# A change to a kernel

A Trainium2 kernel in raw Bass. Each change is traced through the code before it is run; then its result is given, and at the end why.

## The inputs

From the reference program:

~~~python
kernel_name = 'mk_macaron_d1_jaxref_r8_d968ab'
_drawn_inputs = setup_inputs
def setup_inputs(seed: int=0):
    np.random.seed(seed)
    _w = jnp.asarray
    def _L0_attn_setup():
        import jax, jax.numpy as jnp
        import numpy as np
        D_MODEL = 128
        N_HEADS = 4
        N_KV_HEADS = 2
        HEAD_DIM = D_MODEL // N_HEADS
        N_REP = N_HEADS // N_KV_HEADS
        EPS_RMS = 1e-06
        EPS_NORM = 1e-12
        def _rmsnorm(x, w):
            var = jnp.mean(jnp.square(x), axis=-1, keepdims=True)
            return x * jax.lax.rsqrt(var + EPS_RMS) * w
        def _l2norm(x):
            n = jnp.sqrt(jnp.sum(jnp.square(x), axis=-1, keepdims=True))
            return x / jnp.maximum(n, EPS_NORM)
        key = jax.random.key(seed)
        ks = jax.random.split(key, 8)
        B, L = (2, 512)
        s = 0.02
        return {'x': jax.random.normal(ks[0], (B, L, D_MODEL), dtype=jnp.float32), 'norm_w': jnp.ones((D_MODEL,), dtype=jnp.float32), 'Wq': jax.random.normal(ks[1], (D_MODEL, N_HEADS * HEAD_DIM), dtype=jnp.float32) * s, 'Wk': jax.random.normal(ks[2], (D_MODEL, N_KV_HEADS * HEAD_DIM), dtype=jnp.float32) * s, 'Wv': jax.random.normal(ks[3], (D_MODEL, N_KV_HEADS * HEAD_DIM), dtype=jnp.float32) * s, 'Wo': jax.random.normal(ks[4], (N_HEADS * HEAD_DIM, D_MODEL), dtype=jnp.float32) * s, 'gate': jnp.asarray(0.1, dtype=jnp.float32), 'log_temperature': jnp.asarray(np.log(10.0), dtype=jnp.float32)}
    _L0_attn_in = _L0_attn_setup()
    def _L0_ffn_setup():
        import jax, jax.numpy as jnp
        import numpy as np
        DIM = 128
        HIDDEN = 384
        SCALE = 1.0 / 127.0
        def _dequant(w_int, dtype):
            return w_int.astype(dtype) * jnp.asarray(SCALE, dtype)
        key = jax.random.key(seed)
        k_x, k_g, k_u, k_d = jax.random.split(key, 4)
        x = jax.random.normal(k_x, (4, 256, DIM), dtype=jnp.float32)
        w_gate = jax.random.randint(k_g, (HIDDEN, DIM), -127, 128, dtype=jnp.int32)
        w_up = jax.random.randint(k_u, (HIDDEN, DIM), -127, 128, dtype=jnp.int32)
        w_down = jax.random.randint(k_d, (DIM, HIDDEN), -127, 128, dtype=jnp.int32)
        return {'x': x, 'w_gate': w_gate, 'w_up': w_up, 'w_down': w_down}
    _L0_ffn_in = _L0_ffn_setup()
    _d = {'L0_attn_x': _L0_attn_in['x'], 'L0_attn_norm_w': _L0_attn_in['norm_w'], 'L0_attn_Wq': _L0_attn_in['Wq'], 'L0_attn_Wk': _L0_attn_in['Wk'], 'L0_attn_Wv': _L0_attn_in['Wv'], 'L0_attn_Wo': _L0_attn_in['Wo'], 'L0_attn_gate': _L0_attn_in['gate'], 'L0_attn_log_temperature': _L0_attn_in['log_temperature'], 'L0_ffn_w_gate': _L0_ffn_in['w_gate'], 'L0_ffn_w_up': _L0_ffn_in['w_up'], 'L0_ffn_w_down': _L0_ffn_in['w_down']}
    _x0 = _d['L0_attn_x']
    _d['L0_attn_x'] = jax.random.normal(jax.random.fold_in(jax.random.key(seed), 1), (8, 1024, 128), dtype=_x0.dtype)
    del _x0
    return _d
def setup_inputs(seed=0):
    import zlib
    import numpy as np
    out = dict(_drawn_inputs(seed))
    spreads = {'L0_attn_norm_w': (1.0, 0.6)}
    factors = {'L0_attn_Wq': 64.0, 'L0_attn_Wk': 64.0, 'L0_attn_Wv': 64.0, 'L0_attn_Wo': 64.0}
    for name, (base, spread) in spreads.items():
        noise = np.random.default_rng([zlib.crc32(name.encode()), seed]).standard_normal(out[name].shape)
        drawn = base * np.exp(spread * noise) if base else spread * noise
        out[name] = jnp.asarray(drawn.astype(out[name].dtype))
    for name, factor in factors.items():
        out[name] = (out[name] * factor).astype(out[name].dtype)
    return out
~~~

## The kernel

This version passes the check below. Parts that the changes do not touch are left out, as marked.

~~~python
import concourse.bass as bass
from concourse import mybir
from contextlib import ExitStack
dt = mybir.dt
ALU = mybir.AluOpType
ACT = mybir.ActivationFunctionType
AXX = mybir.AxisListType.X
def macaron_kernel(nc, x, norm_w, wq, wk, wv, wo, gate, log_temp, w_gate, w_up, w_down, out):
    f32, f16, bf16, i32 = dt.float32, dt.float16, dt.bfloat16, dt.int32
    P = 128
    B, L, D = x.shape
    HID = w_gate.shape[0]
    NJ = HID // P
    DQ, DK = wq.shape[1], wk.shape[1]
    HD = 32
    NH, NKV = DQ // HD, DK // HD
    NQK = NH + NKV
    TPC = 4
    CH = TPC * P
    NT = B * L // P
    NC = NT // TPC
    TPB = L // P
    QCS = L // CH
    LN_EPS, RMS_EPS, L2_MIN = 1e-5, 1e-6, 1e-12
    QSCALE = 64.0
# ... lines 26 to 29 left out
    with ctx:
        def sb(name, shape, d=f32):
            return ctx.enter_context(nc.sbuf_tensor(name, shape, d))
        def sem(name):
            return ctx.enter_context(nc.semaphore(name))
        X = sb("X", [P, NT, D])
        ident16 = sb("ident16", [P, P], f16)
        ident32 = sb("ident32", [P, P])
        causal = sb("causal", [P, P], bf16)
        ones32 = sb("ones32", [P, HD])
# ... lines 40 to 49 left out
        NQKV = DQ + 2 * DK
# ... lines 51 to 53 left out
        pw = sb("pw", [P, 4])
        ipw = sb("ipw", [P, 4])
        lomax = sb("lomax", [P, 1])
        lo1 = sb("lo1", [1, 1])
        loflag = sb("loflag", [1, 1], i32)
# ... lines 59 to 66 stand in the diff
        lt_t = sb("lt_t", [P, 1])
        bns = sb("bns", [P, TPC, 6])
        MV = [sb(f"MV{i}", [P, TPC, 2]) for i in range(2)]
        RS = [sb(f"RS{i}", [P, TPC]) for i in range(2)]
        XN = sb("XN", [P, TPC, P])
        XS = [sb(f"XS{i}", [P, 2, TPC, P], f16) for i in range(2)]
        XT = [sb(f"XT{i}", [P, 2, CH], f16) for i in range(2)]
        SG = [sb(f"SG{i}", [P, CH]) for i in range(2)]
        H = [sb(f"H{i}", [P, CH]) for i in range(2)]
        HH = [sb(f"HH{i}", [P, NJ, CH], f16) for i in range(2)]
        HL = [sb(f"HL{i}", [P, NJ, CH], f16) for i in range(2)]
        rv = sb("rv", [P, TPC])
        RMS = sb("RMS", [P, TPC])
# ... lines 80 to 94 stand in the diff
        bank = [ctx.enter_context(nc.psum_tensor(f"bank{i}", [P, 2, CH], f32)) for i in range(4)]
        GU = bank[0:2]
# ... lines 97 to 104 stand in the diff
            "w", "wo_in", "one", "wready", "wprep", "wt", "wpe", "kact", "const")]
        (s_stat, s_rstd, s_xn, s_xh, s_xl, s_xp, s_xt, s_gu, s_silu, s_h, s_hh, s_hl, s_dn,
# ... lines 107 to 116 stand in the diff
                step(i, i)
            with eng.Fori(0, (n - head - tail) // 2) as it:
                for u in range(2):
                    step(head + u, it * 2 + (head + u))
            for i in range(n - tail, n):
                step(i, i)
        def tiles(c):
            return X[:, bass.ds(c * TPC, TPC), :] if not isinstance(c, int) else \
                X[:, c * TPC:(c + 1) * TPC, :]
# ... lines 126 to 129 left out
        def ffn_dve(e, ph):
            def stats(k, c):
                if ph == 0:
                    e.wait_ge(s_xin[k % 2], (c - k % 2) * 8 + 16)
                g = c + NC * ph
                if k >= 1 or ph:
                    e.wait_ge(s_stat, 2 * g)
                for t in range(TPC):
                    i = e.bn_stats(bns[:, t, :], tile(c, t))
                i.then_inc(s_stat, 1)
            def aggregate(k, c):
                for t in range(TPC):
                    i = e.bn_aggr(MV[k % 2][:, t, :], bns[:, t, :])
                i.then_inc(s_stat, 1)
            def normalise(k, c):
                g = c + NC * ph
                e.wait_ge(s_rstd, 2 * g + 2)
                if k >= 1 or ph:
                    e.wait_ge(s_xh, g)
                    e.wait_ge(s_xl, g)
                for t in range(TPC):
                    i = e.tensor_scalar(XN[:, t, :], tile(c, t), MV[k % 2][:, t, 0:1],
                                        RS[k % 2][:, t:t + 1], ALU.subtract, ALU.mult)
                i.then_inc(s_xn, 1)
            def xt_out(k, c):
                e.wait_ge(s_xp, c + NC * ph + 1)
                e.tensor_copy(XT[k % 2][:, :, :], XP).then_inc(s_xt, 1)
            def hidden(k, c, j):
                n = (c + NC * ph) * NJ + j
                q = (k * NJ + j) % 2
                e.wait_ge(s_silu, n + 1)
                if (k * NJ + j) >= 2 or ph:
                    e.wait_ge(s_hh, n - 1)
                    e.wait_ge(s_hl, n - 1)
                e.scalar_tensor_tensor(H[q][:, :], SG[q][:, :], k_isilu[:, 0:1], GU[q][:, 1, :],
                                       ALU.mult, ALU.mult).then_inc(s_h, 1)
            def residual(k, c):
                e.wait_ge(s_dn, c + NC * ph + 1)
# ... lines 168 to 195 stand in the diff
                g = c + NC * ph
                e.wait_ge(s_stat, 2 * g + 2)
                if k >= 2 or ph:
                    e.wait_ge(s_xn, g - 1)
                e.tensor_tensor(RS[k % 2][:, :], MV[k % 2][:, :, 1], eps_ln[:, :], ALU.add)\
                    .then_inc(s_rstd, 1)
                e.wait_ge(s_rstd, 2 * g + 1)
                e.tensor_tensor(RS[k % 2][:, :], RS[k % 2][:, :], nhalf[:, 0:TPC], ALU.pow)\
                    .then_inc(s_rstd, 1)
            def x_lo(k, c):
                e.wait_ge(s_xh, c + NC * ph + 1)
                e.tensor_tensor(XS[k % 2][:, 1, :, :], XN[:, :, :], XS[k % 2][:, 0, :, :],
                                ALU.subtract).then_inc(s_xl, 1)
            def h_lo(k, c, j):
                n = (c + NC * ph) * NJ + j
                e.wait_ge(s_hh, n + 1)
# ... lines 212 to 228 stand in the diff
                e.wait_ge(s_xn, g + 1)
                if k >= 2 or ph:
                    e.wait_ge(s_xp, g - 1)
                e.activation(XS[k % 2][:, 0, :, :], XN[:, :, :], ACT.Copy).then_inc(s_xh, 1)
# ... lines 233 to 240 left out
            def h_hi(k, c, j):
                n = (c + NC * ph) * NJ + j
                e.wait_ge(s_h, n + 1)
                if j == 0 and (k >= 2 or ph):
                    e.wait_ge(s_dn, c + NC * ph - 1)
# ... lines 246 to 262 stand in the diff
                e.wait_ge(s_xl, g + 1)
                if k >= 1 or ph:
# ... lines 265 to 270 left out
            def gate_up(k, c, j):
                n = (c + NC * ph) * NJ + j
                q = (k * NJ + j) % 2
                if j == 0:
                    e.wait_ge(s_xt, c + NC * ph + 1)
# ... lines 276 to 283 left out
            def down(k, c):
# ... lines 285 to 288 left out
                for t in range(TPC):
                    passes = [(hp, wp, j) for hp, wp in [(0, 0), (1, 0)] + [(0, 1)] * low
                              for j in range(NJ)]
                    for a, (hp, wp, j) in enumerate(passes):
                        i = e.matmul(DN[k % 2][:, t, :],
                                     (HH, HL)[hp][k % 2][:, j, t * P:(t + 1) * P],
                                     WT[:, wp, 2 * NJ + j, :], start=a == 0,
# ... lines 296 to 327 stand in the diff
        def att_pe(e):
            def scores(k, b, g, hp):
                qc, i = groups[g]
                n = width(g)
                q0 = (qc + 1) * CH - n
# ... lines 333 to 338 stand in the diff
                    i_ = e.matmul(o, KT[k % 2][:, hp, i * P:(i + 1) * P],
                                  QT[k % 2][:, 2 * hp + h, q0:q0 + n], start=True, stop=True)
                if diag:
                    for h in range(2):
                        i_ = e.matmul(SP_[hp][:, h, 0:P], ident16[:, :], causal[:, :], start=False,
                                      stop=True, skip_group_check=True)
                i_.then_inc(a_s, 1)
            def weigh(k, b, g):
                qc, i = groups[g]
                n = width(g)
# ... lines 349 to 404 stand in the diff
                for g in range(NG):
                    if g + 1 < NG:
                        scores(k, b, g + 1, 0)
                        scores(k, b, g + 1, 1)
                    elif k + 1 < B:
# ... lines 410 to 423 stand in the diff
                G = b * NG + g
                for hp in range(2):
                    e.wait_ge(a_s, 2 * G + hp + 1)
                    if hp == 0 and k * NG + g >= 2:
# ... lines 428 to 479 stand in the diff
                e.wait_ge(a_stat, 2 * m + 2)
                if not first:
                    e.wait_ge(a_xn, m)
                    e.wait_ge(a_y, m)
                e.tensor_tensor(rv[:, :], MV[0][:, :, 1], eps_ln[:, :], ALU.add).then_inc(a_coef, 1)
                e.wait_ge(a_coef, 5 * m + 1)
                e.tensor_tensor(RMS[:, :], rv[:, :], eps_rms[:, :], ALU.mult).then_inc(a_coef, 1)
                e.wait_ge(a_coef, 5 * m + 2)
                e.tensor_tensor(RMS[:, :], RMS[:, :], MV[0][:, :, 1], ALU.add)
                e.tensor_tensor(rv[:, :], rv[:, :], nhalf[:, 0:TPC], ALU.pow).then_inc(a_coef, 1)
                e.wait_ge(a_coef, 5 * m + 3)
# ... lines 491 to 537 stand in the diff
            def stats(m, c, first=False):
                if not first:
                    e.wait_ge(a_coef, 5 * m)
                    e.wait_ge(a_stat, 2 * m)
# ... lines 542 to 548 stand in the diff
            def normalise(m, c, first=False):
                e.wait_ge(a_rstd, m + 1)
                if not first:
                    e.wait_ge(a_xl, m)
                for t in range(TPC):
# ... lines 554 to 662 stand in the diff
        def _(e):
            e.dma_start(X[:, 0:TPC, :], xt[:, 0:TPC, :]).then_inc(s_xin[0], 16)
# ... lines 665 to 674 left out
            for c in range(NC):
                e.wait_ge(s_res, NC + c + 1)
                e.dma_start(ot[:, c * TPC:(c + 1) * TPC, :], X[:, c * TPC:(c + 1) * TPC, :])\
                    .then_inc(s_out, 16)
            e.wait_ge(s_out, NC * 16)
        @block.gpsimd
        def _(e):
# ... lines 682 to 689 left out
            e.memset(ST[:, :, :, 3, :], 0.0).then_inc(s_const, 1)
# ... lines 691 to 701 left out
        def _(e):
            e.dma_start(qkvo[:, 0:DQ], wq).then_inc(s_wo_in, 16)
# ... lines 704 to 716 left out
        def _(e):
            n = [0]
            def link(i):
                n[0] += 1
                i.then_inc(s_one, 1)
                e.wait_ge(s_one, n[0])
# ... lines 723 to 738 left out
            e.tensor_scalar(m4[:, 3:4], m4[:, 2:3], 2.0, None, ALU.mult).then_inc(s_wprep, 1)
# ... lines 740 to 755 left out
            for r in range(3):
                e.wait_ge(s_wpe, 4 + r)
                lo, hi = 8 * r, min(8 * r + 8, 6 * NJ)
                src = bank[2 + r // 2][:, r % 2, :].bitcast(f16).rearrange("p (j n) -> p j n", n=P)
# ... lines 760 to 763 left out
            link(e.tensor_tensor(QKVO[:, 1, :], qkvo[:, :], QKVO[:, 0, :], ALU.subtract))
            link(e.tensor_scalar(k_silu[:, :], pw[:, 0:1], 1.0 / 127.0, None, ALU.mult))
            link(e.reciprocal(k_isilu[:, :], k_silu[:, :]))
# ... lines 767 to 774 stand in the diff
                .then_inc(s_wready, 1)
            e.wait_ge(s_const, 2)
# ... lines 777 to 780 left out
        def _(e):
# ... lines 782 to 799 left out
            def ffn(ph):
                with e.If(low > 0):
                    ffn_pe(e, ph, 1)
                with e.Else():
                    ffn_pe(e, ph, 0)
# ... lines 805 to 811 stand in the diff
def kernel(**inputs):
    import numpy as _np
# ... lines 814 to 829 left out
~~~

## The check

Each version is built for the chip and then run in the instruction-level simulator with its race detector on. The run must end, and the outputs must be finite and agree with the reference within bounds. A version can fail by a data race, a semaphore race, a deadlock, NaN or inf, wrong values, a read of memory that it has not written, or a refusal by the build. The simulator fills memory that was never written with NaN and refuses most reads of bytes that still belong to an earlier tile. The race detector takes semaphore waits and drains, with what follows from them, as order. Queue order serves between TensorE's matmuls and transposes, except in the row-tile case below; on another engine it does not order a compute instruction's write after an earlier compute instruction's read, whatever the distance. It also counts as data races, when nothing orders them, two engines on one PSUM bank and 32-partition quadrant, reads included; two matmuls from different row tiles of one tiling mode into one bank and quadrant; and two Pool instructions in which different Q7 cores both read or both write the same 16 partitions, the cores being counted from each operand's start partition. A wait on an engine's compute instruction covers its earlier compute instructions. Most reads of SBUF or PSUM bytes last written under another tensor's name are refused, padding included.

## Change 1, to the kernel above

~~~diff
--- before.py
+++ after.py
@@ -59,8 +59,7 @@
         k_silu = sb("k_silu", [P, 1])
         k_isilu = sb("k_isilu", [P, 1])
         k_ffn = sb("k_ffn", [P, 1])
-        k_p2 = sb("k_p2", [P, 1])
-        k_p64 = sb("k_p64", [P, 1])
+        k_lim = sb("k_lim", [P, 1])
         k_exp = sb("k_exp", [P, 1])
         k_wo = sb("k_wo", [P, 1])
         gate_t = sb("gate_t", [P, 1])
@@ -80,15 +79,17 @@
         A1 = sb("A1", [P, TPC])
         B1 = sb("B1", [P, TPC])
         SQ = sb("SQ", [P, TPC, NQK * HD])
-        SS = sb("SS", [P, TPC, NQK])
-        R = sb("R", [P, TPC, NQK])
+        SS = [sb(f"SS{i}", [P, TPC, NQK]) for i in range(2)]
+        R = [sb(f"R{i}", [P, TPC, NQK]) for i in range(2)]
         QN = sb("QN", [P, TPC, NQK, HD])
         ST = sb("ST", [P, TPC, NQK, 4, HD], f16)
         QT = [sb(f"QT{i}", [P, NH, L], f16) for i in range(2)]
         KT = [sb(f"KT{i}", [P, NKV, L], f16) for i in range(2)]
-        V = [sb(f"V{i}", [P, TPB, DK]) for i in range(2)]
+        V = [sb(f"V{i}", [P, TPB, NQKV]) for i in range(2)]
         PT = [sb(f"PT{i}", [P, NH, CH]) for i in range(2)]
+        PVS = sb("PVS", [P, 2, CH])
         RD = sb("RD", [P, CH])
+        bridge = sb("bridge", [P, 1])
         ON = sb("ON", [P, CH])
         OH = sb("OH", [P, CH], f16)
         OL = sb("OL", [P, CH], f16)
@@ -97,8 +98,7 @@
         XP = bank[2][:, 0, :].bitcast(f16).rearrange("p (s n) -> p s n", s=2)
         DN = [bank[3][:, i, :].rearrange("p (t d) -> p t d", t=TPC) for i in range(2)]
         SP_ = bank[0:2]
-        PV = bank[2][:, 0, :]
-        DEN = bank[2][:, 1, :]
+        PVD = bank[2][:, :, :]
         MB = [bank[3][:, i, :] for i in range(2)]
         s_xin = [sem(f"s_xin{i}") for i in range(2)]
         (s_w, s_wo_in, s_one, s_wready, s_wprep, s_wt, s_wpe, s_kact, s_const) = [sem("s_" + n) for n in (
@@ -107,10 +107,10 @@
          s_res, s_out) = [sem("s_" + n) for n in (
             "stat", "rstd", "xn", "xh", "xl", "xp", "xt", "gu", "silu", "h", "hh", "hl", "dn",
             "res", "out")]
-        (a_stat, a_rstd, a_coef, a_xn, a_y, a_xh, a_xl, a_sq, a_ss, a_r, a_hi, a_lo, a_full,
-         a_free, a_s, a_exp, a_pv, a_on, a_oh, a_ol) = [sem("a_" + n) for n in (
-            "stat", "rstd", "coef", "xn", "y", "xh", "xl", "sq", "ss", "r", "hi", "lo",
-            "full", "free", "s", "exp", "pv", "on", "oh", "ol")]
+        (a_stat, a_rstd, a_coef, a_xn, a_y, a_xh, a_xl, a_sq, a_ss, a_r, a_qn, a_hi, a_h2, a_lo, a_full,
+         a_free, a_cp, a_s, a_exp, a_pv, a_pvc, a_rd, a_on, a_oh, a_ol) = [sem("a_" + n) for n in (
+            "stat", "rstd", "coef", "xn", "y", "xh", "xl", "sq", "ss", "r", "qn", "hi", "h2", "lo",
+            "full", "free", "cp", "s", "exp", "pv", "pvc", "rd", "on", "oh", "ol")]
         block = ctx.enter_context(nc.Block())
         def drive(eng, step, n, head, tail):
             for i in range(head):
@@ -168,28 +168,31 @@
                 e.scalar_tensor_tensor(tiles(c), DN[k % 2], k_ffn[:, 0:1], tiles(c),
                                        ALU.mult, ALU.add).then_inc(s_res, 1)
             def step(k, c):
+                if k >= 2:
+                    residual(k - 2, c - 2)
+                if k + 2 < NC:
+                    normalise(k + 2, c + 2)
+                hidden(k, c, 0)
+                hidden(k, c, 1)
+                if k + 3 < NC:
+                    stats(k + 3, c + 3)
                 if k + 1 < NC:
                     xt_out(k + 1, c + 1)
-                hidden(k, c, 0)
-                if k + 2 < NC:
-                    stats(k + 2, c + 2)
-                    e.wait_ge(s_stat, 2 * (c + 2 + NC * ph) + 1)
-                hidden(k, c, 1)
-                if k + 2 < NC:
-                    aggregate(k + 2, c + 2)
+                if k + 3 < NC:
+                    e.wait_ge(s_stat, 2 * (c + 3 + NC * ph) + 1)
                 hidden(k, c, 2)
-                if k + 2 < NC:
-                    normalise(k + 2, c + 2)
-                if k >= 1:
-                    residual(k - 1, c - 1)
-            for c in range(2):
+                if k + 3 < NC:
+                    aggregate(k + 3, c + 3)
+            for c in range(3):
                 stats(c, c)
                 e.wait_ge(s_stat, 2 * (c + NC * ph) + 1)
                 aggregate(c, c)
-                normalise(c, c)
+                if c < 2:
+                    normalise(c, c)
                 if c == 0:
                     xt_out(0, 0)
-            drive(e, step, NC, 2, 2)
+            drive(e, step, NC, 3, 3)
+            residual(NC - 2, NC - 2)
             residual(NC - 1, NC - 1)
         def ffn_pool(e, ph):
             def rstd(k, c):
@@ -212,17 +215,20 @@
                 e.tensor_tensor(HL[k % 2][:, j, :], H[(k * NJ + j) % 2][:, :], HH[k % 2][:, j, :],
                                 ALU.subtract).then_inc(s_hl, 1)
             def step(k, c):
+                if k >= 1:
+                    h_lo(k - 1, c - 1, 2)
                 if k + 2 < NC:
-                    rstd(k + 2, c + 2)
+                    x_lo(k + 2, c + 2)
                 h_lo(k, c, 0)
                 h_lo(k, c, 1)
-                if k + 2 < NC:
-                    x_lo(k + 2, c + 2)
-                h_lo(k, c, 2)
-            for c in range(2):
+                if k + 3 < NC:
+                    rstd(k + 3, c + 3)
+            for c in range(3):
                 rstd(c, c)
-                x_lo(c, c)
-            drive(e, step, NC, 2, 2)
+                if c < 2:
+                    x_lo(c, c)
+            drive(e, step, NC, 3, 3)
+            h_lo(NC - 1, NC - 1, 2)
         def ffn_act(e, ph):
             def x_hi(k, c):
                 g = c + NC * ph
@@ -246,17 +252,19 @@
                 e.activation(HH[k % 2][:, j, :], H[(k * NJ + j) % 2][:, :], ACT.Copy)\
                     .then_inc(s_hh, 1)
             def step(k, c):
+                if k >= 1:
+                    h_hi(k - 1, c - 1, 2)
                 silu(k, c, 0)
+                if k + 2 < NC:
+                    x_hi(k + 2, c + 2)
                 silu(k, c, 1)
                 h_hi(k, c, 0)
                 silu(k, c, 2)
                 h_hi(k, c, 1)
-                if k + 2 < NC:
-                    x_hi(k + 2, c + 2)
-                h_hi(k, c, 2)
             for c in range(2):
                 x_hi(c, c)
-            drive(e, step, NC, 2, 2)
+            drive(e, step, NC, 3, 3)
+            h_hi(NC - 1, NC - 1, 2)
         def ffn_pe(e, ph, low):
             def x_t(k, c):
                 g = c + NC * ph
@@ -296,32 +304,45 @@
                                      stop=a == len(passes) - 1)
                 i.then_inc(s_dn, 1)
             def step(k, c):
-                if k + 1 < NC:
-                    x_t(k + 1, c + 1)
                 for j in range(NJ):
                     gate_up(k, c, j)
+                    if j == 1 and k + 1 < NC:
+                        x_t(k + 1, c + 1)
                 if k >= 1:
                     down(k - 1, c - 1)
             x_t(0, 0)
-            drive(e, step, NC, 2, 2)
+            drive(e, step, NC, 3, 3)
             down(NC - 1, NC - 1)
         groups = [(qc, i) for qc in range(QCS) for i in range(TPC * (qc + 1))]
         NG = len(groups)
-        USES = {1: [("wo", 1)], 2: [("x", 0)], 3: [("qkv", 0, 0), ("qkv", 0, 1)],
-                5: [("t", 0, 0), ("t", 0, 1)], 6: [("t", 0, 2), ("wo", 0)], 7: [("x", 1)],
-                8: [("qkv", 1, 0), ("qkv", 1, 1)], 10: [("t", 1, 0), ("t", 1, 1)],
-                11: [("t", 1, 2)]}
-        order = [u for g in sorted(USES) for u in USES[g]]
-        NU = len(order)
-        assert NU % 2 == 0
-        FIRST = [u for u in order if u[0] != "wo"]
-        BASE = len(FIRST) - 1
-        LAST = [("wo", 1), ("wo", 0)]
-        def misc(b, u, k=0):
-            if b is None:
-                return FIRST.index(u) % 2, FIRST.index(u)
-            q = (LAST if k == B - 1 else order).index(u)
-            return (BASE + q) % 2, b * NU + BASE + q
+        G0 = TPC
+        USES = {2: [("x", 0)], 3: [("qkv", 0, 0), ("qkv", 0, 1), ("x", 1)],
+                4: [("qkv", 1, 0), ("qkv", 1, 1)], 5: [("wo", 1)],
+                7: [("t", 0, 0), ("t", 0, 1)], 8: [("t", 0, 2), ("wo", 0)],
+                10: [("t", 1, 0), ("t", 1, 1)], 11: [("t", 1, 2)]}
+        FIRST = [("x", 0), ("qkv", 0, 0), ("qkv", 0, 1), ("x", 1), ("qkv", 1, 0), ("qkv", 1, 1)] + \
+                [("t", h, j) for h in range(2) for j in range(3)]
+        def uses_in(k, g):
+            return [u for u in USES.get(g, [])
+                    if not (u[0] != "wo" and k == B - 1) and not (u == ("wo", 1) and k == 0)]
+        seq = [(None, u) for u in FIRST] + [(k, u) for k in range(B) for g in range(NG)
+                                            for u in uses_in(k, g)] + [(B, ("wo", 1))]
+        reads = {a_cp: 0, a_free: 0}
+        USE = {}
+        for n, (k, u) in enumerate(seq):
+            s = a_cp if u[0] == "qkv" else a_free
+            reads[s] += 1
+            USE[k, u] = (n, s, reads[s])
+        PER = {a_cp: 4, a_free: 10, a_full: 14}
+        def at_batch(s, k, b, v):
+            return v if k is None or isinstance(b, int) else v + (b - k) * PER[s]
+        def await_full(e, k, b, u):
+            n = USE[k, u][0]
+            e.wait_ge(a_full, at_batch(a_full, k, b, n + 1))
+            return MB[n % 2]
+        def await_read(e, k, b, u):
+            n, s, v = USE[k, u]
+            e.wait_ge(s, at_batch(s, k, b, v))
         def width(g):
             qc, i = groups[g]
             return CH - max(0, i - TPC * qc) * P
@@ -333,6 +354,9 @@
                 G = b * NG + g
                 if k * NG + g >= 1:
                     e.wait_ge(a_exp, 2 * G + hp - 1)
+                if hp == 0 and i == 0:
+                    u = ("t", qc, 2)
+                    await_read(e, *((k - 1, b - 1) if k else (None, None)), u)
                 diag = i >= TPC * qc
                 for h in range(2):
                     o = SP_[hp][:, h, 0:n]
@@ -349,56 +373,62 @@
                 G = b * NG + g
                 e.wait_ge(a_exp, 2 * G + 2)
                 if i == 0 and k * QCS + qc >= 1:
-                    e.wait_ge(a_on, b * QCS + qc)
+                    e.wait_ge(a_pvc, b * QCS + qc)
                 done = i >= TPC * qc
                 for h in range(NH):
-                    e.matmul(PV[HD * h:HD * h + HD, CH - n:CH], V[k % 2][:, i, HD * (h // 2):
-                             HD * (h // 2) + HD], PT[g % 2][:, h, 0:n], start=i == 0, stop=done,
-                             skip_group_check=True)
+                    v0 = DQ + DK + HD * (h // 2)
+                    e.matmul(PVD[HD * h:HD * h + HD, 0, CH - n:CH], V[k % 2][:, i, v0:v0 + HD],
+                             PT[g % 2][:, h, 0:n], start=i == 0, stop=done, skip_group_check=True)
                 for h in range(NH):
-                    i_ = e.matmul(DEN[HD * h:HD * h + HD, CH - n:CH], ones32[:, :],
+                    i_ = e.matmul(PVD[HD * h:HD * h + HD, 1, CH - n:CH], ones32[:, :],
                                   PT[g % 2][:, h, 0:n], start=i == 0, stop=done,
                                   skip_group_check=True)
                 i_.then_inc(a_pv, 1)
-            def use(b, q, n, u):
-                if not (isinstance(n, int) and n < 2):
-                    e.wait_ge(a_free, n - 1)
-                if u[0] == "qkv" and u[2] == 0:
-                    e.wait_ge(a_free, n)
+            def use(k, b, u):
+                rb = 0 if k is None else b + 1 if u[0] != "wo" else b - u[1]
+                n = USE[k, u][0]
+                q = n % 2
+                if n >= 2:
+                    pk, pu = seq[n - 2]
+                    if k is None or isinstance(b, int):
+                        await_read(e, pk, pk, pu)
+                    else:
+                        await_read(e, pk, b + (pk - k), pu)
                 m16 = MB[q].bitcast(f16)
                 if u[0] == "x":
-                    m = b * 2 + u[1]
-                    e.wait_ge(a_xl, m + 1)
+                    half = u[1]
+                    e.wait_ge(a_xl, rb * 2 + half + 1)
                     for part in range(2):
                         for t in range(TPC):
                             i_ = e.transpose(m16[:, (part * TPC + t) * P:(part * TPC + t + 1) * P],
-                                             XS[0][:, part, t, :], ident16[:, :])
+                                             XS[half][:, part, t, :], ident16[:, :])
                 elif u[0] == "qkv":
+                    half = u[1]
+                    await_read(e, k, b, ("x", half))
                     for t in range(2):
                         tt = 2 * u[2] + t
-                        o = MB[q][:, t * NQKV:(t + 1) * NQKV]
                         for a, (xp, wp) in enumerate([(0, 0), (1, 0), (0, 1)]):
-                            i_ = e.matmul(o, XT[0][:, xp, tt * P:(tt + 1) * P],
+                            i_ = e.matmul(MB[q][:, t * NQKV:(t + 1) * NQKV],
+                                          XT[half][:, xp, tt * P:(tt + 1) * P],
                                           QKVO[:, wp, 0:NQKV], start=a == 0, stop=a == 2)
                 elif u[0] == "t":
-                    m = b * 2 + u[1]
-                    e.wait_ge(a_lo, m + 1)
+                    e.wait_ge(a_lo, rb * 2 + u[1] + 1)
+                    e.wait_ge(a_h2, rb * 2 + u[1] + 1)
                     for h in range(2):
                         for t in range(TPC):
-                            i_ = e.transpose(m16[:, (h * TPC + t) * P:(h * TPC + t + 1) * P],
-                                             ST[:, t, 2 * u[2] + h, :, :].rearrange("p s d -> p (s d)"),
-                                             ident16[:, :])
+                            i_ = e.transpose(
+                                m16[:, (h * TPC + t) * P:(h * TPC + t + 1) * P],
+                                ST[:, t, 2 * u[2] + h, :, :].rearrange("p s d -> p (s d)"),
+                                ident16[:, :])
                 else:
-                    m = b * 2 + u[1]
-                    e.wait_ge(a_ol, m + 1)
+                    e.wait_ge(a_ol, rb * 2 + u[1] + 1)
                     for t in range(TPC):
                         for a, (o_, wp) in enumerate([(OH, 0), (OL, 0), (OH, 1)]):
                             i_ = e.matmul(MB[q][:, t * P:(t + 1) * P], o_[:, t * P:(t + 1) * P],
                                           QKVO[:, wp, NQKV:], start=a == 0, stop=a == 2)
                 i_.then_inc(a_full, 1)
             for u in FIRST:
-                use(0, *misc(None, u), u)
-            e.wait_ge(a_free, len(FIRST))
+                use(None, None, u)
             scores(0, 0, 0, 0)
             scores(0, 0, 0, 1)
             def step(k, b):
@@ -410,14 +440,10 @@
                         scores(k + 1, b + 1, 0, 0)
                         scores(k + 1, b + 1, 0, 1)
                     weigh(k, b, g)
-                    for u in USES.get(g, []):
-                        if (u[0] != "wo" and k + 1 == B) or (u == ("wo", 1) and k == 0):
-                            continue
-                        rows_of = b + 1 if u[0] != "wo" else b - u[1]
-                        use(rows_of, *misc(b, u, k), u)
+                    for u in uses_in(k, g):
+                        use(k, b, u)
             drive(e, step, B, 1, 1)
-            n = B * NU + BASE - NU + len(LAST)
-            use(B - 1, n % 2, n, ("wo", 1))
+            use(B, B, ("wo", 1))
         def att_act(e):
             def exps(k, b, g):
                 n = width(g)
@@ -428,52 +454,63 @@
                         e.wait_ge(a_pv, G - 1)
                     e.activation(PT[g % 2][:, 2 * hp:2 * hp + 2, 0:n], SP_[hp][:, :, 0:n], ACT.Exp,
                                  scale=k_exp[:, 0:1]).then_inc(a_exp, 1)
-            def x_hi(m):
+            def x_hi(m, half):
                 e.wait_ge(a_xn, m + 1)
-                e.activation(XS[0][:, 0, :, :], XN[:, :, :], ACT.Copy).then_inc(a_xh, 1)
-            def squares(kk, m, b, half):
+                e.activation(XS[half][:, 0, :, :], XN[:, :, :], ACT.Copy).then_inc(a_xh, 1)
+            def qkv_out(kk, m, k, b, half):
                 for c in range(2):
-                    q, n = misc(b, ("qkv", half, c))
-                    e.wait_ge(a_full, n + 1)
-                    v = MB[q].rearrange("p (t n) -> p t n", t=2)
+                    src = await_full(e, k, b, ("qkv", half, c))
                     t0 = half * TPC + 2 * c
-                    e.activation(V[kk % 2][:, t0:t0 + 2, :], v[:, :, DQ + DK:NQKV], ACT.Copy)
-                    e.activation(SQ[:, 2 * c:2 * c + 2, :], v[:, :, 0:DQ + DK], ACT.Square)\
-                        .then_inc(a_sq, 1)
-            def stack_hi(b, half):
-                e.wait_ge(a_free, misc(b, ("qkv", half, 1))[1] + 1)
-                for t in range(TPC):
-                    for s in (0, 1):
-                        e.activation(ST[:, t, 0:NH, s, :], QN[:, t, 0:NH, :], ACT.Copy)
-                    for s in (0, 2):
-                        i = e.activation(ST[:, t, NH:NQK, s, :], QN[:, t, NH:NQK, :], ACT.Copy)
-                i.then_inc(a_hi, 1)
+                    e.activation(V[kk % 2][:, t0:t0 + 2, :], src.rearrange("p (t n) -> p t n", t=2),
+                                 ACT.Copy).then_inc(a_cp, 1)
+                await_read(e, k, b, ("qkv", half, 1))
+                t0 = half * TPC
+                if not (isinstance(m, int) and m < 1):
+                    e.wait_ge(a_ss, 2 * m - 1)
+                e.activation(SQ[:, :, :], V[kk % 2][:, t0:t0 + TPC, 0:DQ + DK], ACT.Square)\
+                    .then_inc(a_sq, 1)
+            def stack_hi(m):
+                e.wait_ge(a_qn, m + 1)
+                e.activation(ST[:, :, :, 0, :], QN[:, :, :, :], ACT.Copy).then_inc(a_hi, 1)
             def o_hi(m):
                 e.wait_ge(a_on, m + 1)
                 e.activation(OH[:, :], ON[:, :], ACT.Copy).then_inc(a_oh, 1)
+            def pv_out(m, G, first=False):
+                e.wait_ge(a_pv, G)
+                if not first:
+                    e.wait_ge(a_on, m)
+                e.activation(PVS[:, :, :], PVD, ACT.Copy).then_inc(a_pvc, 1)
             for half in range(2):
-                x_hi(half)
-                squares(0, half, None, half)
-                stack_hi(None, half)
+                x_hi(half, half)
+            for half in range(2):
+                qkv_out(0, half, None, None, half)
+            for half in range(2):
+                stack_hi(half)
             exps(0, 0, 0)
             def step(k, b):
+                m0 = 2 * (b + 1)
                 for g in range(NG):
+                    if g == 0 and k >= 1:
+                        pv_out(b * 2 - 1, b * NG)
+                    if g == G0:
+                        pv_out(b * 2, b * NG + G0, k == 0)
                     if g + 1 < NG:
                         exps(k, b, g + 1)
                     elif k + 1 < B:
                         exps(k + 1, b + 1, 0)
-                    if g == 0 and k >= 1:
+                    if g == 4 and k >= 1:
                         o_hi(b * 2 - 1)
-                    if g == 4:
+                    if g == 7:
                         o_hi(b * 2)
                     if k + 1 < B:
-                        if g in (1, 5):
-                            x_hi((b + 1) * 2 + (g == 5))
-                        if g in (3, 8):
-                            squares(k + 1, (b + 1) * 2 + (g == 8), b, int(g == 8))
-                        if g in (4, 9):
-                            stack_hi(b, int(g == 9))
+                        if g in (1, 2):
+                            x_hi(m0 + g - 1, g - 1)
+                        if g in (3, 5):
+                            qkv_out(k + 1, m0 + (g == 5), k, b, int(g == 5))
+                        if g in (6, 8):
+                            stack_hi(m0 + (g == 8))
             drive(e, step, B, 1, 1)
+            pv_out(B * 2 - 1, B * NG)
             o_hi(B * 2 - 1)
         def att_pool(e):
             def rstds(m, first):
@@ -491,47 +528,50 @@
                 e.tensor_tensor(RMS[:, :], RMS[:, :], nhalf[:, 0:TPC], ALU.pow).then_inc(a_rstd, 1)
                 e.tensor_tensor(A1[:, :], rv[:, :], one[:, :], ALU.add).then_inc(a_coef, 1)
                 e.tensor_tensor(B1[:, :], rv[:, :], MV[0][:, :, 0], ALU.mult).then_inc(a_coef, 1)
-            def x_lo(m):
+            def x_lo(m, half):
                 e.wait_ge(a_xh, m + 1)
-                e.tensor_tensor(XS[0][:, 1, :, :], XN[:, :, :], XS[0][:, 0, :, :], ALU.subtract)\
-                    .then_inc(a_xl, 1)
-            def norms(m):
+                e.tensor_tensor(XS[half][:, 1, :, :], XN[:, :, :], XS[half][:, 0, :, :],
+                                ALU.subtract).then_inc(a_xl, 1)
+            def norms(m, half):
                 e.wait_ge(a_ss, 2 * m + 2)
-                e.tensor_tensor(R[:, :, :], SS[:, :, :],
+                if not (isinstance(m, int) and m < 2):
+                    e.wait_ge(a_qn, m - 1)
+                e.tensor_tensor(R[half][:, :, :], SS[half][:, :, :],
                                 nhalf[:, :].rearrange("p (t h) -> p t h", t=TPC), ALU.pow)\
                     .then_inc(a_r, 1)
             def stack_lo(m):
                 e.wait_ge(a_hi, m + 1)
-                for t in range(TPC):
-                    e.tensor_tensor(ST[:, t, 0:NH, 2, :], QN[:, t, 0:NH, :], ST[:, t, 0:NH, 0, :],
-                                    ALU.subtract)
-                    i = e.tensor_tensor(ST[:, t, NH:NQK, 1, :], QN[:, t, NH:NQK, :],
-                                        ST[:, t, NH:NQK, 0, :], ALU.subtract)
-                i.then_inc(a_lo, 1)
+                e.tensor_tensor(ST[:, :, 0:NH, 2, :], QN[:, :, 0:NH, :], ST[:, :, 0:NH, 0, :],
+                                ALU.subtract)
+                e.tensor_tensor(ST[:, :, NH:NQK, 1, :], QN[:, :, NH:NQK, :],
+                                ST[:, :, NH:NQK, 0, :], ALU.subtract).then_inc(a_lo, 1)
             def o_lo(m):
                 e.wait_ge(a_oh, m + 1)
                 e.tensor_tensor(OL[:, :], ON[:, :], OH[:, :], ALU.subtract).then_inc(a_ol, 1)
             for half in range(2):
                 rstds(half, half == 0)
-                x_lo(half)
-                norms(half)
-                stack_lo(half)
+                x_lo(half, half)
+            norms(0, 0)
+            norms(1, 1)
+            stack_lo(0)
+            stack_lo(1)
             def step(k, b):
-                for g in range(NG):
-                    if g == 0 and k >= 1:
-                        o_lo(b * 2 - 1)
-                    if g == 4:
-                        o_lo(b * 2)
-                    if k + 1 < B:
-                        m = (b + 1) * 2 + (g >= 5)
-                        if g in (0, 4):
-                            rstds((b + 1) * 2 + (g == 4), False)
-                        if g in (1, 5):
-                            x_lo(m)
-                        if g in (3, 8):
-                            norms(m)
-                        if g in (4, 9):
-                            stack_lo((b + 1) * 2 + (g == 9))
+                m0 = 2 * (b + 1)
+                nxt = k + 1 < B
+                if nxt:
+                    rstds(m0, False)
+                    x_lo(m0, 0)
+                    rstds(m0 + 1, False)
+                    x_lo(m0 + 1, 1)
+                if k >= 1:
+                    o_lo(b * 2 - 1)
+                if nxt:
+                    norms(m0, 0)
+                    norms(m0 + 1, 1)
+                    stack_lo(m0)
+                o_lo(b * 2)
+                if nxt:
+                    stack_lo(m0 + 1)
             drive(e, step, B, 1, 1)
             o_lo(B * 2 - 1)
         def att_dve(e):
@@ -542,7 +582,8 @@
                 for t in range(TPC):
                     i = e.bn_stats(bns[:, t, :], tile(c, t))
                 i.then_inc(a_stat, 1)
-            def aggregate(m):
+                e.wait_ge(a_stat, 2 * m + 1)
+                e.memset(bridge[:, :], 0.0)
                 for t in range(TPC):
                     i = e.bn_aggr(MV[0][:, t, :], bns[:, t, :])
                 i.then_inc(a_stat, 1)
@@ -554,109 +595,103 @@
                     i = e.tensor_scalar(XN[:, t, :], tile(c, t), MV[0][:, t, 0:1],
                                         RMS[:, t:t + 1], ALU.subtract, ALU.mult)
                 i.then_inc(a_xn, 1)
+            def add_norm(m, c):
                 e.wait_ge(a_coef, 5 * m + 5)
                 e.wait_ge(a_xn, m + 1)
                 for t in range(TPC):
                     i = e.tensor_scalar(tile(c, t), tile(c, t), A1[:, t:t + 1], B1[:, t:t + 1],
                                         ALU.mult, ALU.subtract)
                 i.then_inc(a_y, 1)
-            def xt_out(b, half):
-                q, n = misc(b, ("x", half))
-                e.wait_ge(a_full, n + 1)
-                e.tensor_copy(XT[0][:, :, :], MB[q].bitcast(f16).rearrange("p (s n) -> p s n", s=2))\
+            def xt_out(k, b, half):
+                src = await_full(e, k, b, ("x", half))
+                e.tensor_copy(XT[half][:, :, :], src.bitcast(f16).rearrange("p (s n) -> p s n", s=2))\
                     .then_inc(a_free, 1)
-            def sums(m):
-                for c in range(1):
-                    e.wait_ge(a_sq, 2 * m + 2)
-                e.tensor_reduce(SS[:, :, :], SQ[:, :, :].rearrange("p t (h d) -> p t h d", d=HD),
+            def sums(m, half):
+                e.wait_ge(a_sq, m + 1)
+                if not (isinstance(m, int) and m < 2):
+                    e.wait_ge(a_r, m - 1)
+                e.tensor_reduce(SS[half][:, :, :], SQ[:, :, :].rearrange("p t (h d) -> p t h d", d=HD),
                                 AXX, ALU.add).then_inc(a_ss, 1)
                 e.wait_ge(a_ss, 2 * m + 1)
-                e.tensor_scalar(SS[:, :, :], SS[:, :, :], k_p2[:, 0:1], L2_MIN * L2_MIN,
+                e.tensor_scalar(SS[half][:, :, :], SS[half][:, :, :], 1.0 / (QSCALE * QSCALE), k_lim[:, 0:1],
                                 ALU.mult, ALU.max).then_inc(a_ss, 1)
-            def unit(m, b, half):
+            def unit(kk, m, half):
                 e.wait_ge(a_r, m + 1)
-                e.tensor_scalar(R[:, :, :], R[:, :, :], k_p64[:, 0:1], None, ALU.mult)\
-                    .then_inc(a_s2, 1)
-                e.wait_ge(a_s2, m + 1)
-                for c in range(2):
-                    q, n = misc(b, ("qkv", half, c))
-                    v = MB[q].rearrange("p (t n) -> p t n", t=2)
-                    i = e.tensor_tensor(
-                        QN[:, 2 * c:2 * c + 2, :, :],
-                        v[:, :, 0:DQ + DK].rearrange("p t (h d) -> p t h d", d=HD),
-                        R[:, 2 * c:2 * c + 2, :].unsqueeze(3).to_broadcast([P, 2, NQK, HD]),
-                        ALU.mult)
-                    i.then_inc(a_free, 1)
-            def t_out(kk, b, half, j):
-                q, n = misc(b, ("t", half, j))
-                e.wait_ge(a_full, n + 1)
-                src = MB[q].bitcast(f16).rearrange("p (h n) -> p h n", h=2)
+                e.wait_ge(a_lo, m)
+                t0 = half * TPC
+                e.tensor_tensor(
+                    QN[:, :, :, :],
+                    V[kk % 2][:, t0:t0 + TPC, 0:DQ + DK].rearrange("p t (h d) -> p t h d", d=HD),
+                    R[half][:, :, :].unsqueeze(3).to_broadcast([P, TPC, NQK, HD]), ALU.mult)\
+                    .then_inc(a_qn, 1)
+            def stack_hi2(m):
+                e.wait_ge(a_hi, m + 1)
+                e.tensor_copy(ST[:, :, 0:NH, 1, :], ST[:, :, 0:NH, 0, :])
+                e.tensor_copy(ST[:, :, NH:NQK, 2, :], ST[:, :, NH:NQK, 0, :]).then_inc(a_h2, 1)
+            def t_out(kk, k, b, half, j):
+                src = await_full(e, k, b, ("t", half, j)).bitcast(f16)
+                src = src.rearrange("p (h n) -> p h n", h=2)
                 cols = slice(half * CH, half * CH + CH)
                 dst = QT[kk % 2][:, 2 * j:2 * j + 2, cols] if j < 2 else KT[kk % 2][:, :, cols]
                 e.tensor_copy(dst, src).then_inc(a_free, 1)
-            def o_norm(m, G, first=False):
-                e.wait_ge(a_pv, G)
-                e.reciprocal(RD[:, :], DEN).then_inc(a_rd, 1)
-                e.wait_ge(a_rd, m + 1)
+            def o_norm(m, first=False):
+                e.wait_ge(a_pvc, m + 1)
                 if not first:
                     e.wait_ge(a_ol, m)
-                e.tensor_tensor(ON[:, :], PV, RD[:, :], ALU.mult).then_inc(a_on, 1)
-            def wo_out(n_q, n, c):
-                e.wait_ge(a_full, n + 1)
-                e.scalar_tensor_tensor(
-                    tiles(c), MB[n_q].rearrange("p (t d) -> p t d", t=TPC), k_wo[:, 0:1], tiles(c),
-                    ALU.mult, ALU.add).then_inc(a_free, 1)
+                e.reciprocal(RD[:, :], PVS[:, 1, :]).then_inc(a_rd, 1)
+                e.wait_ge(a_rd, m + 1)
+                e.tensor_tensor(ON[:, :], PVS[:, 0, :], RD[:, :], ALU.mult).then_inc(a_on, 1)
+            def wo_out(k, b, u, c):
+                src = await_full(e, k, b, u).rearrange("p (t d) -> p t d", t=TPC)
+                e.scalar_tensor_tensor(tiles(c), src, k_wo[:, 0:1], tiles(c), ALU.mult, ALU.add)\
+                    .then_inc(a_free, 1)
             for half in range(2):
                 stats(half, half, half == 0)
-                e.wait_ge(a_stat, 2 * half + 1)
-                aggregate(half)
                 normalise(half, half, half == 0)
-                xt_out(None, half)
-                sums(half)
-                unit(half, None, half)
+                add_norm(half, half)
+                xt_out(None, None, half)
+            sums(0, 0)
+            sums(1, 1)
+            for half in range(2):
+                unit(0, half, half)
+                stack_hi2(half)
                 for j in range(3):
-                    t_out(0, None, half, j)
+                    t_out(0, None, None, half, j)
             def step(k, b):
                 m0 = (b + 1) * 2
                 nxt = k + 1 < B
-                for g in range(NG):
-                    if g in (0, 3) and nxt:
-                        stats(m0 + (g == 3), m0 + (g == 3))
-                        e.wait_ge(a_stat, 2 * (m0 + (g == 3)) + 1)
-                    if g == 0 and k >= 1:
-                        o_norm(b * 2 - 1, b * NG)
-                    if g == 4:
-                        o_norm(b * 2, b * NG + TPC, k == 0)
-                    if g == 0 and nxt:
-                        aggregate(m0)
-                        normalise(m0, m0)
-                    if g == 1:
-                        if k >= 1:
-                            wo_out(*misc(b, ("wo", 1), k), b * 2 - 1)
-                    if nxt:
-                        if g in (2, 7):
-                            xt_out(b, int(g == 7))
-                        if g in (3, 8):
-                            sums(m0 + (g == 8))
-                        if g in (4, 9):
-                            if g == 4:
-                                aggregate(m0 + 1)
-                            unit(m0 + (g == 9), b, int(g == 9))
-                            if g == 4:
-                                normalise(m0 + 1, m0 + 1)
-                        if g in (5, 10):
-                            t_out(k + 1, b, int(g == 10), 0)
-                            t_out(k + 1, b, int(g == 10), 1)
-                        if g in (6, 11):
-                            t_out(k + 1, b, int(g == 11), 2)
-                    if g == 6:
-                        wo_out(*misc(b, ("wo", 0), k), b * 2)
+                if nxt:
+                    stats(m0, m0)
+                    normalise(m0, m0)
+                    add_norm(m0, m0)
+                    stats(m0 + 1, m0 + 1)
+                    normalise(m0 + 1, m0 + 1)
+                    xt_out(k, b, 0)
+                    add_norm(m0 + 1, m0 + 1)
+                    xt_out(k, b, 1)
+                if k >= 1:
+                    o_norm(b * 2 - 1)
+                if nxt:
+                    sums(m0, 0)
+                    sums(m0 + 1, 1)
+                if k >= 1:
+                    wo_out(k, b, ("wo", 1), b * 2 - 1)
+                if nxt:
+                    unit(k + 1, m0, 0)
+                    stack_hi2(m0)
+                o_norm(b * 2, k == 0)
+                if nxt:
+                    for j in range(3):
+                        t_out(k + 1, k, b, 0, j)
+                    unit(k + 1, m0 + 1, 1)
+                    stack_hi2(m0 + 1)
+                wo_out(k, b, ("wo", 0), b * 2)
+                if nxt:
+                    for j in range(3):
+                        t_out(k + 1, k, b, 1, j)
             drive(e, step, B, 1, 1)
-            o_norm(B * 2 - 1, B * NG)
-            n = B * NU + BASE - NU + len(LAST)
-            wo_out(n % 2, n, B * 2 - 1)
-        a_s2 = sem("a_s2")
-        a_rd = sem("a_rd")
+            o_norm(B * 2 - 1)
+            wo_out(B, B, ("wo", 1), B * 2 - 1)
         def at(v):
             return [[0, P], [1, 1]]
         @block.sync
@@ -767,8 +802,9 @@
             link(e.tensor_scalar(k_ffn[:, :], k_silu[:, :], k_silu[:, 0:1], 0.5 / 127.0, ALU.mult,
                                  ALU.mult))
             link(e.tensor_scalar(k_ffn[:, :], k_ffn[:, :], pw[:, 1:2], None, ALU.mult))
-            link(e.tensor_scalar(k_p2[:, :], pw[:, 2:3], pw[:, 2:3], None, ALU.mult))
-            link(e.tensor_scalar(k_p64[:, :], pw[:, 2:3], QSCALE, None, ALU.mult))
+            link(e.tensor_scalar(k_lim[:, :], ipw[:, 2:3], ipw[:, 2:3], None, ALU.mult))
+            link(e.tensor_scalar(k_lim[:, :], k_lim[:, :], (L2_MIN / QSCALE) ** 2, 1e-37, ALU.mult,
+                                 ALU.max))
             link(e.tensor_scalar(k_wo[:, :], gate_t[:, :], pw[:, 2:3], pw[:, 3:4], ALU.mult, ALU.mult))
             e.wait_ge(s_kact, 1)
             e.tensor_scalar(k_exp[:, :], k_exp[:, :], 1.0 / (QSCALE * QSCALE), None, ALU.mult)\
@@ -805,7 +841,7 @@
             ffn(0)
             e.wait_ge(s_res, NC)
             att_pe(e)
-            e.wait_ge(a_free, B * NU + BASE - NU + len(LAST) + 1)
+            await_read(e, B, B, ("wo", 1))
             ffn(1)
 _INS = ["L0_attn_x", "L0_attn_norm_w", "L0_attn_Wq", "L0_attn_Wk", "L0_attn_Wv", "L0_attn_Wo",
         "L0_attn_gate", "L0_attn_log_temperature", "L0_ffn_w_gate", "L0_ffn_w_up", "L0_ffn_w_down"]
~~~

### Trace

1. The diff, hunk by hunk.
 - k_p2 and k_p64 become k_lim. SS and R become pairs, V widens to NQKV = 256 columns, and PVS and bridge are new.
 - PV and DEN become PVD (bank2, both 2 KiB halves). Semaphores a_qn, a_h2, a_cp, a_pvc, a_rd are added; a_s2 goes.
 - FFN on DVE, Pool, ACT and PE: the pipeline deepens to stats at k+3 and residual at k-2, with drive(…,3,3).
 - Attention: USES, FIRST, seq and USE replace misc. The use, scores and weigh waits change, and V supplies q/k for SQ and QN.
 - ACT gains pv_out and a single-stripe stack_hi; DVE gains stack_hi2; Pool and DVE steps are reordered.
 - k_lim is built in the prep, and PE ends with await_read.

2. Sizes: x is (8,1024,128), so NT=64, NC=16, TPB=8, QCS=2, NG=4+8=12, B=8. drive needs (n-head-tail) even: 16-6=10 and 8-2=6 both are. In the loop, u runs 0..1 with k=head+u=3,4 and c=2·it+3+u. Parity of k matches c, and c%3 is never used. H slot q=(3k+j)%2 also keeps parity. V growth is 8·128·4·2=8 KiB, PVS 4 KiB, SS/R small; the total cannot be formed since lines are left out.

3. FFN DVE: does `stats` at k+3 overwrite bns before aggregate read it? stats waits s_stat≥2g, which is aggregate g-1's own increment. MV[k%2] with k+3: aggregate(k+3) writes MV[(k+1)%2], last read by normalise(k+1), issued in step k-1, and by rstd(k+1). On DVE a write after a read of the same engine needs an order. stats(k+3) does not wait on s_xn. In step k, however, normalise(k+2) waits s_rstd and s_xh≥g(k+2), that is x_hi(k+1) done, which waited s_xn≥g(k+1)+1. So normalise(k+1) finished before, and rstd(k+1) precedes it. In the prologue, aggregate(2) writes MV[0], read by normalise(0); normalise(1) waited s_xh≥1, hence s_xn≥1. For ph=1 the same holds with g. Closed.

4. RS on Pool: rstd(k+3) waits s_xn≥g-1, the normalise of g-2. Pool's step k: x_lo(k+2) before rstd(k+3). rstd(2) in the prologue waits s_xn≥1. Fine. XS[(k+2)%2] rewritten by x_hi waits s_xp≥g-1. Fine. XT[(k+1)%2] written by xt_out(k+1) in DVE step k after hidden(k,1); it must follow the gate_up(k-1) reads. hidden(k-1,2) waited s_silu, which followed s_gu of k-1. Closed.

5. FFN waiting cycle, step k. PE: gate_up(k,0), (k,1), x_t(k+1), (k,2), down(k-1). gate_up needs GU slots freed by hidden(n-2). DVE: residual(k-2), normalise(k+2), hidden 0, 1, stats(k+3), xt_out(k+1), hidden 2. normalise(k+2) waits rstd(k+2) (Pool step k-1), xh, xl of k+1 (step k-1). x_lo(k+1) in Pool step k-1 precedes h_lo(k-1,0). x_hi(k+2) on ACT waits s_xn, after silu(k,0); DVE normalise needs only residual(k-2), whose down(k-2) is in PE step k-1. down(k-2) needs HL(k-2,2), at Pool step k-1 start, and HH(k-2,2), at ACT step k-1 start. PE step k-1's down precedes gate_up(k). No cycle. hidden(k,1) overwrites H of (k-1,2): n=3k+1, waits s_hh≥3k, s_hl≥3k, meaning indices ≤3k-1 done, namely (k-1,2): Pool step k start. hidden(k,0) waits ≥3k-1. x_lo(k+2) on Pool before h_lo(k,0) waits ACT x_hi(k+2), before silu(k,1). Closed. HH (k%2) at h_hi(k,0) waits s_dn≥c-1, down(k-2). At k=1, h_hi(0,2) follows in step 1 with j=2, fine. DN[k%2] reuse by down(k) at PE step k+1 after residual(k-2) (DVE step k): its wait lines are left out. Bank3 halves: s_xp and XP are in bank2, and x_t's wait s_xt is in left-out lines.

6. Use numbering: FIRST is 12 uses, 0..11. a_cp counts 4, a_free 8. For k=0: x0,qkv00,qkv01,x1,qkv10,qkv11 (wo1 skipped), t×3, wo0, t×3 = 13. For k≥1: 14. k=7: wo1 and wo0 only. PER a_full 14 and parity even: k≥1 loops consistent. The loop's traced k are 1 and 2; b = 2it+1+u, shift (b-k)·14. a_free per k: x2, t6, wo2 = 10; a_cp 4. Consistent. In `use`, pk=k or k-1, with b+(pk-k): at_batch adds (b'-pk)·PER. If pk=0 and k=1: USE[0,…] for n-2; k=1's uses start x0,qkv00; n-2 are t(0;1,1), t(0;1,2). From USE[0] value at b=1+2it: at_batch(v,0,b-1) adds 2it·10. Correct. k=7 int: exact.

7. Is the scores wait right? scores at i==0 for qc: awaits ("t",qc,2) of (k-1). At scores(k+1,b+1,0,0) called in step k, k-1→k. t_out runs on DVE in order, so all earlier QT/KT copies are covered; V comes by a_cp earlier through the chain. QT reads by batch k-2 precede. Fine.

8. SQ: a_sq≥m+1, sums follows. x_hi(m,half): XS[half] read by x transposes of m-2, awaited? ACT's qkv_out(m-2) followed a_full of qkv, after them. XN is overwritten by normalise waiting a_xl≥m, so x_hi of m-1 done as well. bns: stats waits a_stat≥2m; bn_aggr after a_stat wait. MV[0] overwritten: stats waits a_coef≥5m, and B1's read is last; normalise m-1 reads MV too: add_norm waited a_xn. For stats(m0+1) followed by add_norm(m0): stats comes after add_norm(m0). For m0+1→next batch likewise. Rstds m waits a_xn, a_y ≥m. In DVE the normalise of m0+1 writes XN after a_xl≥m0+1. Fine.

9. QN: unit(m) waits a_lo≥m, where stack_lo(m-1) waited a_hi. stack_lo(m) reads ST stripe 0 only, while stack_hi2 reads it too. ST rewriting by stack_hi(m): needs transposes of m-1 done and stack_hi2(m-1). stack_hi waits a_qn≥m+1. Before unit(m0+1) DVE runs t_out(half 0, j 0..2), which await a_full, so transposes are done. stack_hi2(m-1) precedes a_h2, on which the transposes waited. Prologue and batch crossing: t_out of half 1 precedes the next unit. Stack_lo(m) waits a_hi. ST stripe layout: Q is hi,hi,lo,0; K is hi,lo,hi in its first three. Product hi·hi+hi·lo+lo·hi, as before.

10. PVS: pv_out(m) waits a_pv G and a_on≥m. The first is b·2 at k=0, true. a_pvc wait in weigh: i==0 and qc total b·2+qc. PE weigh(k,4) waits a_pvc≥2b+1: ACT at g==4 pv_out waits a_pv≥12b+4, then exps(g+1). exps(4) was issued at g=3. No cycle. At step k+1, g=0: pv_out waits a_pv≥12b; weigh(0) waits a_pvc; exps(0) done earlier. PE's scores ahead wait exps and, at i==0, the read of `("t", qc, 2)`. The ACT copy spans two banks, 1024 fp32 per partition, within bounds; PE on the same bank is excluded by the waits.

11. OH/OL reuse: o_hi(m) waits a_on≥m+1; does anything order it after wo matmuls of m-1? The path is o_norm(m) on DVE after wo_out(m-1)? Order: o_norm(2b-1), wo_out(2b-1), o_norm(2b), wo_out(2b), next o_norm(2b+1). wo_out awaits a_full. Closed. RD reads end at a_on; o_norm waits a_ol≥m, after a_on.

12. Deadlock in attention, steady k. DVE prefix: xt_out(0) at PE g=2, xt_out(1) at g=3, o_norm(2b-1) needs ACT pv_out at g=0. PE g=3 issues qkv00, qkv01, then x1, which waits n-2 = qkv00 read by ACT at g=3: qkv_out(0) occurs after exps(4); scores(4) were already issued at g=3 before weigh. qkv_out needs qkv01, which is before x1. Good. Then scores(5) on PE. qkv10 at g=4 awaits x1 read (DVE). DVE needs a_rstd from Pool: Pool prefix x_lo waits x_hi on ACT g=1,2, where o_lo(2b-1) comes later with ACT o_hi at g=4. wo1 at g=5 waits o_lo. Pool: o_lo(2b-1), norms(m0) needs sums(m0), after o_norm(2b-1). DVE sums(1) needs SQ at ACT g=5, V from qkv1 at PE g=4. ACT g=5's SQ waits a_ss≥2m-1: sums(m0) reduce. DVE wo_out(2b-1) awaits PE g=5. PE g=5 first issues scores(6), needing exps(5) issued at ACT g=4; weigh(5) too. Good. unit(m0), a_r, a_lo; stack_hi ACT g=6. o_norm(2b) needs pv_out at ACT g=4. t at PE g=7 needs a_h2, a_lo; Pool stack_lo(m0) waits a_hi at ACT g=6, fed by exps(7), scores(7) at PE g=6. o_hi(2b) ACT g=7 needs DVE o_norm(2b) before t_out. t0,2 and wo0 at g=8; t00, t01 read by DVE. Pool o_lo(2b) follows. ACT g=8 stack_hi(m0+1) needs unit(m0+1) after t_out(0,2). PE g=8 t02, then wo0. Good: 10 and 11 follow.

13. k_lim: maximum on SS·p-scaled sums: original SS·p2 with floor 1e-24 and R·p·64. Now SS/4096 to -0.5 gives 64/√SS; the floor (1e-12·ip/64)² is the floor 1e-24/p²/4096. Same, above 1e-37 normally. The mixed immediate and pointer scalar is legal. ipw exists in the base; its writer is unseen.

14. V column: v0=DQ+DK+32·(h//2)=192 on, right. Prologue: `sums(0,0)` then ACT's SQ for half 1 waits a_ss≥1. PE qkv10 awaits x1. unit(0), t. MB PE end: await_read(B,B,wo1) exact. V[kk%2] overwritten by qkv_out in step k for k+1: readers weigh of k-1, done by a_pvc at g=0 (ACT pv_out waited a_pv). unit reads earlier, before t_out. bank3 entry: s_res wait covers DN.

15. Forecast: no fault was found. The riskiest new access is PVD recycling and the pv_out copy from bank 2, closed by `e.wait_ge(a_pvc, b * QCS + qc)` and `e.wait_ge(a_pv, G)`. What remains is unseen SBUF space and omitted waits.

Verdict before the run: it passes the check (chance of passing: 72 in 100).

### Result

The version passed the check.

## Why change 1 passed

A near version failed with a data race:

~~~text
RaceCondition: Single-core race (core 0)
READ(QT1) without proper synchronization with prior op WRITE(QT1) which is DVE instruction #760, but this READ is only synchronized with DVE instructions through #759.
Prior Instruction I-2888 : DVE TensorCopy wait:S[a_full]>=R[DVE_tmp_2885] out=[dt.float16@QT1_set+2560:[[4096, 128], [1024, 2], [1, 512]]] in=[dt.float16@bank3_set+1024:[[2048, 128], [1, 1024]]]  update:S[a_free]++1
[cut]
~~~

From that version to this one:

~~~diff
--- before.py
+++ after.py
@@ -355,4 +355,7 @@
                 if k * NG + g >= 1:
                     e.wait_ge(a_exp, 2 * G + hp - 1)
+                if hp == 0 and i == 0:
+                    u = ("t", qc, 2)
+                    await_read(e, *((k - 1, b - 1) if k else (None, None)), u)
                 diag = i >= TPC * qc
                 for h in range(2):
@@ -427,5 +430,4 @@
             for u in FIRST:
                 use(None, None, u)
-            await_read(e, None, None, FIRST[-1])
             scores(0, 0, 0, 0)
             scores(0, 0, 0, 1)
~~~

The easiest place to break is the score matmul's read of QT and KT, written by `t_out` copies on DVE. In `scores`, `if hp == 0 and i == 0:` followed by `await_read` of `("t", qc, 2)` from the previous batch (or the prologue) covers it: that is the half's last copy, and by the check's rule a wait on an engine's compute instruction covers its earlier compute instructions.

The near version had only the prologue wait. Later batches relied on `use` awaiting its second-previous use. Half 0 is safe: `("t", 1, 0)` at g=10 awaits `("t", 0, 2)` before the next batch's first scores at g=11. For half 1, `("t", 1, 2)` awaits only `("t", 1, 0)`. In middle batches, `("x", 0)` at g=2 awaits `("t", 1, 1)` before scores(4). In the last batch `uses_in` drops everything but "wo", and `("wo", 1)` comes at g=5, after scores(4), (5) and (6).

The message fits. `QT1_set+2560` is head 2, column 512, so `("t", 1, 1)`; the reader is synchronised only through DVE #759, one short of #760. The reader is unnamed; likely it is scores(4) of k=7, which uses `QT[1]`. The rule comes from the code and the message.

On a chip. No chip run of this version is shown, and a pass in the simulator leaves that open.

The trace in hindsight. The forecast was right. Step 7 decided it: it names the `("t", qc, 2)` wait, maps k-1 correctly for scores issued one step ahead, and covers the earlier DVE copies. It does not show why the last batch needs that wait, and step 15 ranks the PVD copy as riskier.

Step 2 is false: "V growth is 8·128·4·2=8 KiB". DK is 64 and NQKV is 256, so growth is 8·192·4·2 = 12 KiB. Step 1 is also wrong that `a_rd` is added: the version before had `a_rd = sem("a_rd")`, and the diff only moves it into the list.

Step 5's DN reuse and step 13's ipw rested on left-out lines. The pass settles the build's space and, for the simulator, those two doubts.

To carry over. When a consumer's order comes from the waits of interleaved double-buffer uses, recheck the last trip, where some uses are skipped: an operand read there may need its own wait on its last writer.
